# A change to a kernel

A Trainium2 kernel in Tile for eight cores. Each change is traced through the code before it is run; then its result is given, and at the end why.

## The inputs

From the reference program:

~~~python
kernel_name = 'mk_seq_postln_d1_jaxref_r8_7c2ab9'
~~~

The reference program's inputs, by name, type and shape, before any split over the cores:

~~~text
L0_attn_x: bfloat16 [8, 256, 256]
L0_attn_Wq: bfloat16 [256, 256]
L0_attn_Wk: bfloat16 [64, 256]
L0_attn_Wv: bfloat16 [64, 256]
L0_attn_Wo: bfloat16 [256, 256]
L0_ffn_gate_w: bfloat16 [32, 256]
L0_ffn_w11: bfloat16 [32, 128, 256]
L0_ffn_w33: bfloat16 [32, 128, 256]
L0_ffn_w22: bfloat16 [32, 256, 128]
L0_ffn_sw1: bfloat16 [256, 256]
L0_ffn_sw2: bfloat16 [256, 256]
L0_ffn_sw3: bfloat16 [256, 256]
~~~

## The kernel

This version passes the check below. Lines that stand in the diff are not repeated here, as marked.

~~~python
import math
import ml_dtypes
import numpy as np
import concourse.bass as bass
import concourse.tile as tile
from concourse import mybir
ALL = ("core_a", "core_b", "hbm")
# ... lines 8 to 21 stand in the diff
        "L0_ffn_w11": (ALL, None, None),
# ... lines 23 to 66 stand in the diff
        omine = [cst.tile([128, 256], BF16, name=f"omine{c}") for c in range(2)]
# ... lines 68 to 137 stand in the diff
                    T.transpose(t[:, o:o + 128], w[:, 2 * p + el, dc * 128:(dc + 1) * 128], idb)
# ... lines 139 to 304 stand in the diff
        V.max(out=m8[:], in_=gm[:])
        pen = wk.tile([128, 8], F32, name="pen")
        V.tensor_scalar(out=pen[:], in0=gm[:], scalar1=m8[:, 3:4], scalar2=-1e30, op0=ALU.is_lt, op1=ALU.mult)
        ml = wk.tile([128, 32], F32, name="ml")
        V.tensor_tensor(out=ml[:].rearrange("p (g e) -> p g e", g=8), in0=lg[:].rearrange("p (g e) -> p g e", g=8),
# ... lines 310 to 390 stand in the diff
~~~

## The check

Each version is built for the chip and then run in the instruction-level simulator with its race detector on. The run must end, and the outputs must be finite and agree with the reference within bounds. A version can fail by a data race, a semaphore race, a deadlock, NaN or inf, wrong values, a read of memory that it has not written, or a refusal by the build. The simulator fills memory that was never written with NaN and refuses most reads of bytes that still belong to an earlier tile. Tile gives a tile its slot at its first write; tiles of one tag take their slots in the order in which the code first writes them, while other ready work may be reordered; a deadlock over slots is found when the kernel is built. The race detector takes semaphore waits and drains, with what follows from them, as order. Queue order serves between TensorE's matmuls and transposes, except in the row-tile case below; on another engine it does not order a compute instruction's write after an earlier compute instruction's read, whatever the distance. It also counts as data races, when nothing orders them, two engines on one PSUM bank and 32-partition quadrant, reads included; two matmuls from different row tiles of one tiling mode into one bank and quadrant; and two Pool instructions in which different Q7 cores both read or both write the same 16 partitions, the cores being counted from each operand's start partition. A wait on an engine's compute instruction covers its earlier compute instructions. Most reads of SBUF or PSUM bytes last written under another tensor's name are refused, padding included.

## Change 1, to the kernel above

~~~diff
--- before.py
+++ after.py
@@ -8,14 +8,15 @@
 F32 = mybir.dt.float32
 BF16 = mybir.dt.bfloat16
 F16 = mybir.dt.float16
+U16 = mybir.dt.uint16
 ACT = mybir.ActivationFunctionType
 ALU = mybir.AluOpType
 AX = mybir.AxisListType
 PSUM = bass.MemoryType.PSUM
 H, G, D, S = 16, 4, 16, 256
-NLO = 8
-NEG = -30000.0
+NEG = -1e30
 GROUPS = [list(range(8))]
+NPB = ml_dtypes.bfloat16
 def input_shard_spec():
     return {
         "L0_attn_x": (ALL, None, None),
@@ -23,44 +24,49 @@
         "L0_ffn_w33": (ALL, None, None),
         "L0_ffn_w22": (ALL, None, None),
     }
+def expert_of(m):
+    n, q = m // 4, m % 4
+    p, r = n // 4, n % 4
+    return (2 * r + q // 2) * 4 + 2 * p + q % 2
 def _tables():
-    slopes = (2.0 ** (-8.0 / H)) ** np.arange(1, H + 1)
     p = np.arange(128)[:, None]
     j = np.arange(128)[None, :]
     off = np.sqrt(128.0 + p - j)
-    diag = np.sqrt(np.maximum(p - j, 0))
-    bias = np.zeros((128, H, 256), np.float64)
-    for h in range(H):
-        bias[:, h, :128] = -slopes[h] * off
-        bias[:, h, 128:] = np.where(j <= p, -slopes[h] * diag, NEG)
-    hi = bias.astype(np.float16)
-    lo = (bias - hi.astype(np.float64))[:, :NLO].astype(np.float16)
+    diag = np.where(j <= p, np.sqrt(np.maximum(p - j, 0)), 0)
+    dist = np.concatenate([off, diag], axis=1)
+    hi = np.zeros((128, 4, 256), NPB)
+    lo = np.zeros((128, 4, 256), NPB)
+    for k in range(4):
+        b = -(2.0 ** (-(k + 1) / 2)) * dist
+        hi[:, k] = b.astype(NPB)
+        lo[:, k] = (b - hi[:, k].astype(np.float64)).astype(NPB)
+        hi[:, k, 128:] = np.where(j <= p, hi[:, k, 128:].astype(np.float64), NEG).astype(NPB)
+    tab = np.stack([hi, lo], axis=1).reshape(128, -1).view(np.uint16)
     eye = np.eye(128)
-    idents = np.concatenate(
-        [eye.astype(ml_dtypes.bfloat16).view(np.uint16), eye.astype(np.float16).view(np.uint16)], axis=1
-    )
-    row = np.arange(128) % 64
-    qm = -(row >= 32).astype(np.float32)
-    km = -((row // 16) % 2).astype(np.float32)
-    masks = np.stack([qm, km], axis=1).astype(np.float32)
-    sel = np.zeros((32, 32, 128), np.float32)
-    for e in range(32):
-        sel[e, e] = 1.0
-    return hi, lo, idents, masks, sel.astype(ml_dtypes.bfloat16)
+    qm = -(np.arange(128) % 32 >= 16).astype(np.float32)
+    ids = np.concatenate(
+        [eye.astype(NPB).view(np.uint16), eye.astype(np.float16).view(np.uint16),
+         np.stack([qm, qm], axis=1).astype(np.float32).view(np.uint16)], axis=1)
+    sel = np.zeros((128, 8, 128), np.float32)
+    for rnd in range(2):
+        for k in range(4):
+            for q in range(4):
+                sel[32 * k + expert_of(16 * rnd + 4 * k + q), 4 * rnd + q] = 1.0
+    return tab, ids, sel.astype(NPB).reshape(128, -1)
 def kernel(tc, ins, outs):
     nc = tc.nc
-    out = outs[0]
-    hi, lo, idents, masks, sel = _tables()
-    c_bias = nc.inline_tensor(hi.reshape(128, -1), name="c_bias")
-    c_lo = nc.inline_tensor(lo.reshape(128, -1), name="c_lo")
-    c_id = nc.inline_tensor(idents, name="c_id")
-    c_mask = nc.inline_tensor(masks, name="c_mask")
-    c_sel = nc.inline_tensor(sel.reshape(32, -1), name="c_sel")
+    tab, ids, sel = _tables()
+    consts = dict(
+        tab=nc.inline_tensor(tab, name="c_tab"),
+        ids=nc.inline_tensor(np.ascontiguousarray(ids), name="c_ids"),
+        sel=nc.inline_tensor(sel, name="c_sel"),
+    )
     with (
         tc.tile_pool(name="cst", bufs=1) as cst,
         tc.tile_pool(name="wk", bufs=2) as wk,
-        tc.tile_pool(name="big", bufs=3, space=PSUM) as big,
-        tc.tile_pool(name="yp", bufs=1, space=PSUM) as yp,
+        tc.tile_pool(name="psa", bufs=3, space=PSUM) as psa,
+        tc.tile_pool(name="pss", bufs=1, space=PSUM) as pss,
+        tc.tile_pool(name="psy", bufs=1, space=PSUM) as psy,
     ):
         mine = [cst.tile([128, 1536], BF16, name=f"mine{p}") for p in range(2)]
         every = [cst.tile([128, 8, 1536], BF16, name=f"every{p}") for p in range(2)]
@@ -68,70 +74,122 @@
         oall = [cst.tile([128, 8, 256], BF16, name=f"oall{c}") for c in range(2)]
         with tc.collective(
             replica_groups=GROUPS, shared_outs=[t[:] for t in every + oall], sems=4
-        ) as cc:
-            _body(tc, nc, ins, out, cst, wk, big, yp, cc, mine, every, omine, oall,
-                  c_bias, c_lo, c_id, c_mask, c_sel)
-def _body(tc, nc, ins, out, cst, wk, big, yp, cc, mine, every, omine, oall,
-          c_bias, c_lo, c_id, c_mask, c_sel):
-    V, A, P, T = nc.vector, nc.scalar, nc.gpsimd, nc.tensor
-    def load(shape, dt, name, src, eng):
-        t = cst.tile(shape, dt, name=name)
-        eng.dma_start(out=t[:], in_=src)
-        return t
-    rows = lambda a: a.rearrange("(c p) d -> p c d", p=128)
-    xs = load([128, 2, 256], BF16, "xs", rows(ins["L0_attn_x"][0, :, :]), nc.sync)
-    ids = load([128, 256], mybir.dt.uint16, "ids", c_id[:, :], nc.scalar)
-    wq = load([128, 2, 256], BF16, "wq", rows(ins["L0_attn_Wq"][:, :]), nc.sync)
-    wkv = cst.tile([128, 256], BF16, name="wkv")
-    nc.scalar.dma_start(out=wkv[0:64, :], in_=ins["L0_attn_Wk"][:, :])
-    nc.sync.dma_start(out=wkv[64:128, :], in_=ins["L0_attn_Wv"][:, :])
-    msk = load([128, 2], F32, "msk", c_mask[:, :], nc.scalar)
-    w11 = load([128, 4, 256], BF16, "w11", ins["L0_ffn_w11"].rearrange("e i d -> i e d"), nc.sync)
-    w33 = load([128, 4, 256], BF16, "w33", ins["L0_ffn_w33"].rearrange("e i d -> i e d"), nc.gpsimd)
-    w22 = load([128, 4, 2, 128], BF16, "w22", ins["L0_ffn_w22"].rearrange("e (c p) i -> p e c i", p=128), nc.sync)
-    bias = load([128, H, 256], F16, "bias", c_bias[:, :].rearrange("p (h k) -> p h k", h=H), nc.scalar)
-    blo = load([128, NLO, 256], F16, "blo", c_lo[:, :].rearrange("p (h k) -> p h k", h=NLO), nc.gpsimd)
-    wo = load([128, 2, 256], BF16, "wo", rows(ins["L0_attn_Wo"][:, :]), nc.sync)
-    gw = load([32, 256], BF16, "gw", ins["L0_ffn_gate_w"][:, :], nc.gpsimd)
-    sw1 = load([128, 2, 256], BF16, "sw1", rows(ins["L0_ffn_sw1"][:, :]), nc.sync)
-    sw3 = load([128, 2, 256], BF16, "sw3", rows(ins["L0_ffn_sw3"][:, :]), nc.gpsimd)
-    sw2 = load([128, 2, 256], BF16, "sw2", rows(ins["L0_ffn_sw2"][:, :]), nc.sync)
-    sl = load([32, 32, 128], BF16, "sl", c_sel[:, :].rearrange("p (e k) -> p e k", e=32), nc.gpsimd)
-    idb = ids[:, 0:128].bitcast(BF16)
-    idh = ids[:, 128:256].bitcast(F16)
-    nhalf = cst.tile([128, 1], F32, name="nhalf")
-    P.memset(nhalf[:], -0.5)
-    def ps(shape, dt):
-        return big.tile(shape, dt, name="ps", tag="ps")
-    xT = cst.tile([128, 2, 256], BF16, name="xT")
-    t = ps([128, 2, 256], BF16)
-    for dc in range(2):
+        ) as cc, tc.manual_schedule():
+            Body(tc, nc, ins, outs[0], cst, wk, psa, pss, psy, cc, mine, every, omine, oall, consts).run()
+class Body:
+    def __init__(self, tc, nc, ins, out, cst, wk, psa, pss, psy, cc, mine, every, omine, oall, consts):
+        self.__dict__.update(locals())
+    def a(self, shape, dt):
+        return self.psa.tile(shape, dt, name="pa", tag="pa")
+    def s(self, shape, dt):
+        return self.pss.tile(shape, dt, name="pb", tag="pb")
+    def y(self, shape, dt):
+        return self.psy.tile(shape, dt, name="py", tag="py")
+    def loads(self):
+        nc, cst, ins, consts = self.nc, self.cst, self.ins, self.consts
+        def load(shape, dt, name, src, eng):
+            t = cst.tile(shape, dt, name=name)
+            eng.dma_start(out=t[:], in_=src)
+            return t
+        rows = lambda a: a.rearrange("(c p) d -> p c d", p=128)
+        self.xs = load([128, 2, 256], BF16, "xs", rows(ins["L0_attn_x"][0, :, :]), nc.sync)
+        ids = load([128, 260], U16, "ids", consts["ids"][:, :], nc.scalar)
+        self.wq = load([128, 2, 256], BF16, "wq", rows(ins["L0_attn_Wq"][:, :]), nc.sync)
+        self.wkv = cst.tile([128, 256], BF16, name="wkv")
+        nc.scalar.dma_start(out=self.wkv[0:64, :], in_=ins["L0_attn_Wk"][:, :])
+        nc.sync.dma_start(out=self.wkv[64:128, :], in_=ins["L0_attn_Wv"][:, :])
+        self.tab = load([128, 2, 4, 256], BF16, "tab", consts["tab"].bitcast(BF16)[:, :].rearrange("p (l j k) -> p l j k", l=2, j=4), nc.scalar)
+        self.w33 = load([128, 4, 256], BF16, "w33", ins["L0_ffn_w33"].rearrange("e i d -> i e d"), nc.gpsimd)
+        self.w11 = load([128, 4, 256], BF16, "w11", ins["L0_ffn_w11"].rearrange("e i d -> i e d"), nc.sync)
+        self.w22 = load([128, 4, 2, 128], BF16, "w22", ins["L0_ffn_w22"].rearrange("e (c p) i -> p e c i", p=128), nc.scalar)
+        self.wo = load([128, 2, 256], BF16, "wo", rows(ins["L0_attn_Wo"][:, :]), nc.gpsimd)
+        self.sw1 = load([128, 2, 256], BF16, "sw1", rows(ins["L0_ffn_sw1"][:, :]), nc.gpsimd)
+        self.sw3 = load([128, 2, 256], BF16, "sw3", rows(ins["L0_ffn_sw3"][:, :]), nc.gpsimd)
+        self.sw2 = load([128, 2, 256], BF16, "sw2", rows(ins["L0_ffn_sw2"][:, :]), nc.gpsimd)
+        self.gw = load([32, 256], BF16, "gw", ins["L0_ffn_gate_w"][:, :], nc.gpsimd)
+        self.sel = load([128, 8, 128], BF16, "sel", consts["sel"][:, :].rearrange("p (e k) -> p e k", e=8), nc.gpsimd)
+        self.idb = ids[:, 0:128].bitcast(BF16)
+        self.idh = ids[:, 128:256].bitcast(F16)
+        self.qm = ids[:, 256:258].bitcast(F32)
+    def consts_and_warmup(self):
+        nc, cst = self.nc, self.cst
+        nc.scalar.preload_act_table(ACT.Exp)
+        z = cst.tile([128, 512], BF16, name="zero")
+        nc.vector.memset(z[:], 0.0)
+        t = self.y([128, 512], F32)
+        for _ in range(6):
+            nc.tensor.matmul(t[:], z[:, 0:128], z[:], start=True, stop=True)
+        self.nhalf = cst.tile([128, 1], F32, name="nhalf")
+        nc.gpsimd.memset(self.nhalf[:], -0.5)
+        self.idg = [self.idb]
+        for g in range(1, 4):
+            t = cst.tile([128, 128], BF16, name=f"idg{g}")
+            nc.gpsimd.tensor_scalar(out=t[:], in0=self.idb, scalar1=float(4.0 ** -g), scalar2=None, op0=ALU.mult)
+            self.idg.append(t[:])
+    def prep(self):
+        nc, cst = self.nc, self.cst
+        T, V, A = nc.tensor, nc.vector, nc.scalar
+        idb = self.idb
+        self.xT = cst.tile([128, 2, 256], BF16, name="xT")
+        t = self.s([128, 2, 256], BF16)
+        for dc in range(2):
+            for c in range(2):
+                T.transpose(t[:, dc, c * 128:(c + 1) * 128], self.xs[:, c, dc * 128:(dc + 1) * 128], idb)
+        V.tensor_copy(self.xT[:], t[:])
+        self.wkx = cst.tile([128, 2, 4, 8, 16], BF16, name="wkx")
+        self.wvT = cst.tile([128, 2, 64], BF16, name="wvT")
+        t = self.a([128, 2, 128], BF16)
+        for dc in range(2):
+            T.transpose(t[:, dc, :], self.wkv[:, dc * 128:(dc + 1) * 128], idb)
+        tq = self.a([128, 2, 256], BF16)
+        for dc in range(2):
+            for c in range(2):
+                T.transpose(tq[:, dc, c * 128:(c + 1) * 128], self.wq[:, c, dc * 128:(dc + 1) * 128], idb)
+        for dc in range(2):
+            V.tensor_copy(self.wkx[:, dc], t[:, dc, 0:64].rearrange("p (g x) -> p g x", g=4).unsqueeze(2).to_broadcast([128, 4, 8, 16]))
+        self.wqx = cst.tile([128, 2, 16, 2, 16], BF16, name="wqx")
+        src = tq[:].rearrange("p dc (h x) -> p dc h x", h=16)
+        A.mul(self.wqx[:, :, :, 0, :], src, 0.25)
+        V.tensor_scalar(out=self.wqx[:, :, :, 1, :], in0=src, scalar1=0.25, scalar2=None, op0=ALU.mult)
+        A.copy(self.wvT[:], t[:, :, 64:128])
+        self.qA = [cst.tile([128, 4, 128], BF16, name=f"qA{c}") for c in range(2)]
+        self.kH = cst.tile([128, 4, 256], BF16, name="kH")
+        self.kL = cst.tile([128, 4, 256], BF16, name="kL")
+        self.va = cst.tile([128, 2, 4, 33], BF16, name="va")
+        V.memset(self.va[:, :, :, 16:17], 1.0)
+    def project(self, c):
+        nc, xT = self.nc, self.xT
+        T, V, A = nc.tensor, nc.vector, nc.scalar
+        cs = slice(c * 128, (c + 1) * 128)
+        t = self.a([128, 2, 4, 128], F32)
+        for g in range(4):
+            for dc in range(2):
+                T.matmul(t[:, 0, g, :], self.wkx[:, dc, g].rearrange("p r x -> p (r x)"), xT[:, dc, cs], start=dc == 0, stop=dc == 1)
+        for g in range(4):
+            for dc in range(2):
+                T.matmul(t[:, 1, g, :], self.wqx[:, dc, 4 * g:4 * g + 4].rearrange("p h c x -> p (h c x)"), xT[:, dc, cs], start=dc == 0, stop=dc == 1)
+        yield
+        A.copy(self.kH[:, :, cs], t[:, 0])
+        V.tensor_sub(self.kL[:, :, cs], t[:, 0], self.kH[:, :, cs])
+        yield
+        hiq = self.wk.tile([128, 4, 128], BF16, name="hiq")
+        A.copy(hiq[:], t[:, 1])
+        V.scalar_tensor_tensor(out=self.qA[c][:], in0=hiq[:], scalar=self.qm, in1=t[:, 1], op0=ALU.mult, op1=ALU.add)
+        yield
+    def values(self):
+        nc = self.nc
+        t = self.s([128, 2, 64], F32)
         for c in range(2):
-            T.transpose(t[:, dc, c * 128:(c + 1) * 128], xs[:, c, dc * 128:(dc + 1) * 128], idb)
-    V.tensor_copy(xT[:], t[:])
-    wqT = cst.tile([128, 2, 256], BF16, name="wqT")
-    wkvT = cst.tile([128, 2, 128], BF16, name="wkvT")
-    t = ps([128, 2, 256], BF16)
-    for dc in range(2):
-        for c in range(2):
-            T.transpose(t[:, dc, c * 128:(c + 1) * 128], wq[:, c, dc * 128:(dc + 1) * 128], idb)
-    A.mul(wqT[:], t[:], 0.25)
-    t = ps([128, 2, 128], BF16)
-    for dc in range(2):
-        T.transpose(t[:, dc, :], wkv[:, dc * 128:(dc + 1) * 128], idb)
-    V.tensor_copy(wkvT[:], t[:])
-    wqx = cst.tile([128, 2, 8, 2, 4, 16], BF16, name="wqx")
-    wkx = cst.tile([128, 2, 4, 2, 4, 16], BF16, name="wkx")
-    for dc in range(2):
-        for c in range(4):
-            src = wqT[:, dc, :].rearrange("p (j h x) -> p (j h) x", j=8, h=2).unsqueeze(2).to_broadcast([128, 16, 4, 16])
-            dst = wqx[:, dc].rearrange("p j h c x -> p (j h) c x")
-        V.tensor_copy(dst, src)
-        srck = wkvT[:, dc, 0:64].rearrange("p (g x) -> p g x", g=4).unsqueeze(2).to_broadcast([128, 4, 8, 16])
-        V.tensor_copy(wkx[:, dc].rearrange("p g h c x -> p g (h c) x"), srck)
-    def shard_piece(p):
-        t = ps([128, 1536], BF16)
-        for i, w in enumerate((w11, w33)):
+            for dc in range(2):
+                nc.tensor.matmul(t[:, c, :], self.xT[:, dc, c * 128:(c + 1) * 128], self.wvT[:, dc, :], start=dc == 0, stop=dc == 1)
+        v = t[:].rearrange("p c (g x) -> p c g x", g=4)
+        nc.vector.tensor_copy(self.va[:, :, :, 0:16], v)
+        nc.vector.tensor_sub(self.va[:, :, :, 17:33], v, self.va[:, :, :, 0:16])
+    def shard_piece(self, p):
+        nc, idb = self.nc, self.idb
+        T = nc.tensor
+        t = self.a([128, 1536], BF16)
+        for i, w in enumerate((self.w11, self.w33)):
             for el in range(2):
                 for dc in range(2):
                     o = i * 512 + el * 256 + dc * 128
@@ -139,166 +197,134 @@
         for el in range(2):
             for c in range(2):
                 o = 1024 + el * 256 + c * 128
-                T.transpose(t[:, o:o + 128], w22[:, 2 * p + el, c, :], idb)
-        V.tensor_copy(mine[p][:, 0:768], t[:, 0:768])
-        A.copy(mine[p][:, 768:1536], t[:, 768:1536])
-        return cc.remote_dma_broadcast_einops(
-            every[p][:], mine[p][:], remote_sem=cc.sems[p], repeat="R p c -> S p R c")
-    incs = []
-    qT = [None, None]
-    kT = [None, None]
-    va = [None, None]
-    def project(c):
-        ts_ = slice(c * 128, (c + 1) * 128)
-        qT[c] = cst.tile([128, 8, 128], BF16, name=f"qT{c}")
-        kT[c] = cst.tile([128, 4, 128], BF16, name=f"kT{c}")
-        va[c] = cst.tile([128, 4, 33], BF16, name=f"va{c}")
-        t = ps([128, 8, 128], F32)
-        for j in range(8):
-            for dc in range(2):
-                T.matmul(t[:, j, :], wqx[:, dc, j].rearrange("p h c x -> p (h c x)"), xT[:, dc, ts_], start=dc == 0, stop=dc == 1)
-        hiq = wk.tile([128, 8, 128], BF16, name="hiq")
-        A.copy(hiq[:], t[:])
-        V.scalar_tensor_tensor(out=qT[c][:], in0=hiq[:], scalar=msk[:, 0:1], in1=t[:], op0=ALU.mult, op1=ALU.add)
-        t = ps([128, 6, 128], F32)
-        for g in range(4):
-            for dc in range(2):
-                T.matmul(t[:, g, :], wkx[:, dc, g].rearrange("p h c x -> p (h c x)"), xT[:, dc, ts_], start=dc == 0, stop=dc == 1)
-        hik = wk.tile([128, 4, 128], BF16, name="hik")
-        A.copy(hik[:], t[:, 0:4, :])
-        V.scalar_tensor_tensor(out=kT[c][:], in0=hik[:], scalar=msk[:, 1:2], in1=t[:, 0:4, :], op0=ALU.mult, op1=ALU.add)
-        for dc in range(2):
-            T.matmul(t[:, 4, 0:64], xT[:, dc, ts_], wkvT[:, dc, 64:128], start=dc == 0, stop=dc == 1)
-        vp = t[:, 4, 0:64].rearrange("p (g x) -> p g x", g=4)
-        V.memset(va[c][:, :, 32:33], 1.0)
-        V.tensor_copy(va[c][:, :, 0:16], vp)
-        V.tensor_sub(va[c][:, :, 16:32], vp, va[c][:, :, 0:16])
-    project(0)
-    incs.append(shard_piece(0))
-    project(1)
-    incs.append(shard_piece(1))
-    pT = [None, None]
-    def scores(c):
+                T.transpose(t[:, o:o + 128], self.w22[:, 2 * p + el, c, :], idb)
+        yield
+        m = self.mine[p]
+        nc.vector.tensor_copy(m[:, 0:1024], t[:, 0:1024])
+        nc.scalar.copy(m[:, 1024:1536], t[:, 1024:1536])
+        self.incs.append(self.cc.remote_dma_broadcast_einops(
+            self.every[p][:], m[:], remote_sem=self.cc.sems[p], repeat="R p c -> S p R c"))
+        yield
+    def scores(self, c, sset):
+        T = self.nc.tensor
+        n = 4 if c == 0 else 2
+        w = 128 * (c + 1)
+        ks = slice(128, 256) if c == 0 else slice(0, 256)
+        kk = slice(0, 128) if c == 0 else slice(0, 256)
+        tiles = [self.a([128, 2, n, w], F32) for _ in range(2)]
+        bank = lambda j: tiles[j // 2][:, j % 2]
+        for i in range(n):
+            g = sset * n + i
+            for l in range(2 if g < 3 else 1):
+                for j in range(4):
+                    T.matmul(bank(j)[:, i, :], self.idg[g], self.tab[:, l, j, ks], start=(i == 0 and l == 0), stop=False)
+        for i in range(n):
+            g = sset * n + i
+            for l, k in enumerate((self.kH, self.kL)):
+                for j in range(4):
+                    r = slice(32 * j, 32 * j + 32)
+                    T.matmul(bank(j)[:, i, :], self.qA[c][r, g, :], k[r, g, kk], start=False, stop=(i == n - 1 and l == 1))
+        return bank
+    def softmax(self, c, sset, bank, evac_act):
+        nc = self.nc
+        T, V, A = nc.tensor, nc.vector, nc.scalar
+        n = 4 if c == 0 else 2
         nk = c + 1
-        nb = 8 // nk
-        pt = [cst.tile([128, H, 128], F16, name=f"pT{c}_{k}") for k in range(nk)]
-        nmax = cst.tile([128, H], F32, name=f"nmax{c}")
-        for b in range(H // nb):
-            s = ps([128, 2, nb // 2, nk * 128], F32)
-            ksl = slice(128, 256) if c == 0 else slice(0, 256)
-            for par in range(2):
-                hsl = slice(b * nb + par, (b + 1) * nb, 2)
-                low = b * nb < NLO
-                T.matmul(s[:, par], idh, bias[:, hsl, ksl], start=True, stop=False)
-                if low:
-                    T.matmul(s[:, par], idh, blo[:, hsl, ksl], start=False, stop=False)
-            for i in range(nb // 2):
-                for par in range(2):
-                    h = b * nb + 2 * i + par
-                    r = slice(64 * par, 64 * par + 64)
-                    for k in range(nk):
-                        T.matmul(s[:, par, i, k * 128:(k + 1) * 128], qT[c][r, h // 2, :], kT[k][r, h // 4, :],
-                                 start=False, stop=(i == nb // 2 - 1 and k == nk - 1))
-            nm = nmax[:, b * nb:(b + 1) * nb]
-            V.tensor_reduce(out=nm.rearrange("p (a i) -> p a i", a=2), in_=s[:], axis=AX.X, op=ALU.max, negate=True)
-            pr = wk.tile([128, nb, nk * 128], F16, name="pr", tag="pr")
-            for i in range(nb // 2):
-                for par in range(2):
-                    A.activation(out=pr[:, 2 * i + par, :], in_=s[:, par, i, :], func=ACT.Exp,
-                                 bias=nm[:, par * (nb // 2) + i:par * (nb // 2) + i + 1], scale=1.0)
-            tp = ps([128, nk, nb, 128], F16)
-            for i in range(nb):
-                for k in range(nk):
-                    T.transpose(tp[:, k, i, :], pr[:, i, k * 128:(k + 1) * 128], idh)
+        late = None
+        for j in range(4):
+            nm = self.wk.tile([128, n], F32, name="nm", bufs=4)
+            V.tensor_reduce(out=nm[:], in_=bank(j), axis=AX.X, op=ALU.max, negate=True)
+            yield
+            pr = self.wk.tile([128, n, nk, 128], F16, name="pr", bufs=3)
+            for i in range(n):
+                A.activation(out=pr[:, i].rearrange("p k q -> p (k q)"), in_=bank(j)[:, i, :], func=ACT.Exp, bias=nm[:, i:i + 1], scale=1.0)
+            if late is not None:
+                self.p_out(c, sset, *late, evac_act)
+            late = (j, pr)
+            yield
+        self.p_out(c, sset, *late, evac_act)
+        yield
+    def p_out(self, c, sset, j, pr, evac_act):
+        n, nk = (4, 1) if c == 0 else (2, 2)
+        tp = self.y([128, n, nk, 128], F16)
+        for i in range(n):
             for k in range(nk):
-                V.tensor_copy(pt[k][:, b * nb:(b + 1) * nb, :], tp[:, k])
-        pT[c] = pt
-    x1f = [None, None]
-    x1T = [None, None]
-    cb = [None, None]
-    woT = cst.tile([128, 2, 256], BF16, name="woT")
-    t = ps([128, 2, 256], BF16)
-    for kc in range(2):
-        for dc in range(2):
-            T.transpose(t[:, kc, dc * 128:(dc + 1) * 128], wo[:, dc, kc * 128:(kc + 1) * 128], idb)
-    A.copy(woT[:], t[:])
-    s1T = cst.tile([128, 2, 2, 256], BF16, name="s1T")
-    s2T = cst.tile([128, 2, 256], BF16, name="s2T")
-    gwT = cst.tile([128, 2, 32], BF16, name="gwT")
-    def prep_shared():
-        t = ps([128, 7, 256], BF16)
-        for w, sw in enumerate((sw1, sw3)):
-            for dc in range(2):
-                for ic in range(2):
-                    T.transpose(t[:, 2 * w + dc, ic * 128:(ic + 1) * 128], sw[:, ic, dc * 128:(dc + 1) * 128], idb)
-        for ic in range(2):
-            for dc in range(2):
-                T.transpose(t[:, 4 + ic, dc * 128:(dc + 1) * 128], sw2[:, dc, ic * 128:(ic + 1) * 128], idb)
-        for dc in range(2):
-            T.transpose(t[:, 6, dc * 32:(dc + 1) * 32], gw[:, dc * 128:(dc + 1) * 128], idb[0:32, 0:32])
-        A.copy(s1T[:].rearrange("p w c i -> p (w c) i"), t[:, 0:4, :])
-        V.tensor_copy(s2T[:], t[:, 4:6, :])
-        V.tensor_copy(gwT[:], t[:, 6, 0:64].rearrange("p (c e) -> p c e", c=2))
-    def rstd_of(mv):
-        ve = wk.tile([128, 1], F32, name="ve")
-        V.tensor_scalar(out=ve[:], in0=mv[:, 1:2], scalar1=1e-5, scalar2=None, op0=ALU.add)
-        rs = wk.tile([128, 1], F32, name="rs")
-        P.tensor_tensor(out=rs[:], in0=ve[:], in1=nhalf[:], op=ALU.pow)
+                self.nc.tensor.transpose(tp[:, i, k, :], pr[:, i, k, :], self.idh)
+        dst = self.pT[c][:, j, n * sset:n * sset + n]
+        if evac_act:
+            self.nc.scalar.copy(dst, tp[:])
+        else:
+            self.nc.vector.tensor_copy(dst, tp[:])
+    def rstd_of(self, mv):
+        ve = self.wk.tile([128, 1], F32, name="ve")
+        self.nc.vector.tensor_scalar(out=ve[:], in0=mv[:, 1:2], scalar1=1e-5, scalar2=None, op0=ALU.add)
+        rs = self.wk.tile([128, 1], F32, name="rs")
+        self.nc.gpsimd.tensor_tensor(out=rs[:], in0=ve[:], in1=self.nhalf[:], op=ALU.pow)
         return rs
-    def finish_attn(c):
-        o = ps([128, 2, 8, 64], F32)
+    def chain(self, c):
+        nc, wk, cst, idb = self.nc, self.wk, self.cst, self.idb
+        T, V, A = nc.tensor, nc.vector, nc.scalar
+        o = self.s([128, H, 17], F32)
         for h in range(H):
             for k in range(c + 1):
-                T.matmul(o[:, h // 8, h % 8, 0:33], pT[c][k][:, h, :], va[k][:, h // 4, :], start=k == 0, stop=k == c)
-        ov = o[:].rearrange("p a b x -> p (a b) x")
+                pt = self.pT[c][:, h % 4, h // 4, k, :]
+                T.matmul(o[:, h, :], pt, self.va[:, k, h // 4, 0:17], start=(h == 0 and k == 0), stop=False)
+                T.matmul(o[:, h, 0:16], pt, self.va[:, k, h // 4, 17:33], start=False, stop=(h == H - 1 and k == c))
+        yield
         rs = wk.tile([128, H], F32, name="rsum")
-        V.reciprocal(rs[:], ov[:, :, 32])
-        oc = wk.tile([128, H, 16], F32, name="oc")
-        V.tensor_reduce(out=oc[:], in_=ov[:, :, 0:32].rearrange("p h (l x) -> p h x l", l=2), axis=AX.X, op=ALU.add)
+        V.reciprocal(rs[:], o[:, :, 16])
         on = wk.tile([128, H, 16], F32, name="on")
-        V.tensor_mul(on[:], oc[:], rs[:].unsqueeze(2).to_broadcast([128, H, 16]))
+        V.tensor_mul(on[:], o[:, :, 0:16], rs[:].unsqueeze(2).to_broadcast([128, H, 16]))
         oh = wk.tile([128, 2, 256], BF16, name="oh")
         onf = on[:].rearrange("p h x -> p (h x)")
         V.tensor_copy(oh[:, 0, :], onf)
         V.tensor_sub(oh[:, 1, :], onf, oh[:, 0, :])
-        t = ps([128, 4, 128], BF16)
+        yield
+        t = self.s([128, 4, 128], BF16)
         for hl in range(2):
             for kc in range(2):
                 T.transpose(t[:, 2 * hl + kc, :], oh[:, hl, kc * 128:(kc + 1) * 128], idb)
+        yield
         oT = wk.tile([128, 4, 128], BF16, name="oT")
         V.tensor_copy(oT[:], t[:])
-        hp = ps([128, 256], F32)
-        T.matmul(hp[:], idb, xs[:, c, :], start=True, stop=False)
-        for hl in range(2):
-            for kc in range(2):
-                T.matmul(hp[:], oT[:, 2 * hl + kc, :], woT[:, kc, :], start=False, stop=(hl == 1 and kc == 1))
+        yield
+        hp = self.s([128, 256], F32)
+        T.matmul(hp[:], idb, self.xs[:, c, :], start=True, stop=False)
+        for q in range(4):
+            T.matmul(hp[:], oT[:, q, :], self.woT[:, q % 2, :], start=False, stop=q == 3)
+        yield
         st = wk.tile([128, 6], F32, name="st")
         V.bn_stats(out=st[:], in_=hp[:])
         mv = wk.tile([128, 2], F32, name="mv")
         V.bn_aggr(out=mv[:], in_=st[:])
-        rstd = rstd_of(mv)
-        xf = cst.tile([128, 256], F32, name=f"x1f{c}")
+        rstd = self.rstd_of(mv)
+        yield
+        xh = cst.tile([128, 2, 256], BF16, name=f"x1h{c}")
+        V.tensor_scalar(out=xh[:, 0, :], in0=hp[:], scalar1=mv[:, 0:1], scalar2=rstd[:], op0=ALU.subtract, op1=ALU.mult)
+        xf = wk.tile([128, 256], F32, name="x1f")
         V.tensor_scalar(out=xf[:], in0=hp[:], scalar1=mv[:, 0:1], scalar2=rstd[:], op0=ALU.subtract, op1=ALU.mult)
-        xh = cst.tile([128, 2, 256], BF16, name=f"x1h{c}")
-        A.copy(xh[:, 0, :], xf[:])
+        x1T = self.x1T[c]
+        t = self.s([128, 4, 128], BF16)
+        for dc in range(2):
+            T.transpose(t[:, dc, :], xh[:, 0, dc * 128:(dc + 1) * 128], idb)
+        yield
+        V.tensor_copy(x1T[:, 0:2, :], t[:, 0:2, :])
         V.tensor_sub(xh[:, 1, :], xf[:], xh[:, 0, :])
-        t = ps([128, 4, 128], BF16)
-        for hl in range(2):
-            for dc in range(2):
-                T.transpose(t[:, 2 * hl + dc, :], xh[:, hl, dc * 128:(dc + 1) * 128], idb)
-        x1T[c] = cst.tile([128, 4, 128], BF16, name=f"x1T{c}")
-        V.tensor_copy(x1T[c][:], t[:])
-        x1f[c] = xh
-    def gate(c):
-        lp = ps([128, 32], F32)
+        self.x1h[c] = xh
+        yield "x1"
+        for dc in range(2):
+            T.transpose(t[:, 2 + dc, :], xh[:, 1, dc * 128:(dc + 1) * 128], idb)
+        yield
+        V.tensor_copy(x1T[:, 2:4, :], t[:, 2:4, :])
+        yield
+        lp = self.s([128, 32], F32)
         for q in range(4):
-            T.matmul(lp[:], x1T[c][:, q, :], gwT[:, q % 2, :], start=q == 0, stop=q == 3)
+            T.matmul(lp[:], x1T[:, q, :], self.gwT[:, q % 2, :], start=q == 0, stop=q == 3)
+        yield
+        th = wk.tile([128, 32], F32, name="th")
+        A.activation(out=th[:], in_=lp[:], func=ACT.Tanh, scale=0.5)
         lg = wk.tile([128, 32], F32, name="lg")
         V.tensor_copy(lg[:], lp[:])
-        th = wk.tile([128, 32], F32, name="th")
-        A.activation(out=th[:], in_=lp[:], func=ACT.Tanh, scale=0.5)
-        sg = wk.tile([128, 32], F32, name="sgm")
-        V.tensor_scalar(out=sg[:], in0=th[:], scalar1=0.5, scalar2=0.5, op0=ALU.mult, op1=ALU.add)
         gm = wk.tile([128, 8], F32, name="gm")
         V.tensor_reduce(out=gm[:], in_=lg[:].rearrange("p (g e) -> p g e", g=8), axis=AX.X, op=ALU.max)
         m8 = wk.tile([128, 8], F32, name="m8")
@@ -310,81 +336,209 @@
                         in1=pen[:].unsqueeze(2).to_broadcast([128, 8, 4]), op=ALU.add)
         n8 = wk.tile([128, 8], F32, name="n8")
         V.max(out=n8[:], in_=ml[:])
+        sg = wk.tile([128, 32], F32, name="sgm")
+        V.tensor_scalar(out=sg[:], in0=th[:], scalar1=0.5, scalar2=0.5, op0=ALU.mult, op1=ALU.add)
         w = wk.tile([128, 32], F32, name="w")
         ws = wk.tile([128, 1], F32, name="ws")
         V.scalar_tensor_tensor(out=w[:], in0=ml[:], scalar=n8[:, 5:6], in1=sg[:], op0=ALU.is_ge, op1=ALU.mult, accum_out=ws[:])
         wr = wk.tile([128, 1], F32, name="wr")
         V.reciprocal(wr[:], ws[:])
-        cf = wk.tile([128, 32], BF16, name="cf")
-        V.tensor_scalar(out=cf[:], in0=w[:], scalar1=wr[:], scalar2=2.5, op0=ALU.mult, op1=ALU.mult)
-        t = ps([32, 128], BF16)
-        T.transpose(t[:], cf[:], idb)
-        cT = wk.tile([32, 128], BF16, name="cT")
+        cf = wk.tile([128, 4, 32], BF16, name="cf")
+        V.tensor_scalar(out=cf[:], in0=w[:].unsqueeze(1).to_broadcast([128, 4, 32]), scalar1=wr[:], scalar2=2.5, op0=ALU.mult, op1=ALU.mult)
+        yield
+        t = self.s([128, 128], BF16)
+        T.transpose(t[:], cf[:].rearrange("p r e -> p (r e)"), idb)
+        yield
+        cT = wk.tile([128, 128], BF16, name="cT")
         V.tensor_copy(cT[:], t[:])
-        cb[c] = cst.tile([128, 32, 128], BF16, name=f"cb{c}")
-        for b in range(4):
-            t = ps([128, 8, 128], F32)
-            for e in range(8):
-                T.matmul(t[:, e, :], sl[:, 8 * b + e, :], cT[:], start=True, stop=True)
-            A.copy(cb[c][:, 8 * b:8 * b + 8, :], t[:])
-    def moe(c, pieces):
-        xT1 = x1T[c]
-        y = yp.tile([128, 256], F32, name="y", tag="y")
-        T.matmul(y[:], idb, x1f[c][:, 0, :], start=True, stop=False)
-        T.matmul(y[:], idb, x1f[c][:, 1, :], start=False, stop=False)
-        def up(gu, i, w1, w3):
+        self.cT[c] = cT
+        yield "c"
+    def spread(self, c, rnd):
+        T, A = self.nc.tensor, self.nc.scalar
+        tiles = [self.a([128, 2, 4, 128], F32) for _ in range(2)]
+        for q in range(4):
+            for k in range(4):
+                r = slice(32 * k, 32 * k + 32)
+                T.matmul(tiles[k // 2][:, k % 2, q, :], self.sel[r, 4 * rnd + q, :], self.cT[c][r, :], start=q == 0, stop=q == 3)
+        for i in range(2):
+            A.copy(self.cb[c][:, 4 * rnd + 2 * i:4 * rnd + 2 * i + 2], tiles[i][:])
+    def prep_shared(self):
+        nc, idb = self.nc, self.idb
+        T = nc.tensor
+        t = self.a([128, 7, 256], BF16)
+        for w, sw in enumerate((self.sw1, self.sw3)):
             for dc in range(2):
-                T.matmul(gu[:, 0, i, :], w1[dc], xT1[:, dc, :], start=dc == 0, stop=dc == 1)
+                for ic in range(2):
+                    T.transpose(t[:, 2 * w + dc, ic * 128:(ic + 1) * 128], sw[:, ic, dc * 128:(dc + 1) * 128], idb)
+        for ic in range(2):
             for dc in range(2):
-                T.matmul(gu[:, 1, i, :], w3[dc], xT1[:, dc, :], start=dc == 0, stop=dc == 1)
-        def act(gu, n, cbv):
-            sgt = wk.tile([128, 4, 128], BF16, name="sgt", bufs=3)
-            A.activation(out=sgt[:, 0:n, :], in_=gu[:, 0, 0:n, :], func=ACT.Silu)
-            h2 = wk.tile([128, 4, 128], BF16, name="h2", bufs=3)
-            V.tensor_mul(h2[:, 0:n, :], sgt[:, 0:n, :], gu[:, 1, 0:n, :])
-            if cbv is None:
-                return h2
-            h3 = wk.tile([128, 4, 128], BF16, name="h3", bufs=3)
-            V.tensor_mul(h3[:].rearrange("p (r e) t -> p r e t", r=2), h2[:].rearrange("p (r e) t -> p r e t", r=2), cbv)
-            return h3
-        gu = ps([128, 2, 4, 128], F32)
-        for ic in range(2):
-            up(gu, ic, [s1T[:, 0, dc, ic * 128:(ic + 1) * 128] for dc in range(2)],
-               [s1T[:, 1, dc, ic * 128:(ic + 1) * 128] for dc in range(2)])
-        h2 = act(gu, 2, None)
-        for ic in range(2):
-            T.matmul(y[:], h2[:, ic, :], s2T[:, ic, :], start=False, stop=False)
-        for p in pieces:
-            ev = every[p]
-            for r in range(4):
-                gu = ps([128, 2, 4, 128], F32)
-                for q in range(4):
-                    rk, el = 2 * r + q // 2, q % 2
-                    up(gu, q, [ev[:, rk, el * 256 + dc * 128:el * 256 + dc * 128 + 128] for dc in range(2)],
-                       [ev[:, rk, 512 + el * 256 + dc * 128:512 + el * 256 + dc * 128 + 128] for dc in range(2)])
-                cbv = cb[c][:, 8 * r:8 * r + 8, :].rearrange("p (r e) t -> p r e t", r=2)[:, :, 2 * p:2 * p + 2, :]
-                h3 = act(gu, 4, cbv)
-                for q in range(4):
-                    rk, el = 2 * r + q // 2, q % 2
-                    T.matmul(y[:], h3[:, q, :], ev[:, rk, 1024 + el * 256:1024 + el * 256 + 256],
-                             start=False, stop=(p == pieces[-1] and r == 3 and q == 3))
-        st = wk.tile([128, 6], F32, name="st")
+                T.transpose(t[:, 4 + ic, dc * 128:(dc + 1) * 128], self.sw2[:, dc, ic * 128:(ic + 1) * 128], idb)
+        for dc in range(2):
+            T.transpose(t[:, 6, dc * 32:(dc + 1) * 32], self.gw[:, dc * 128:(dc + 1) * 128], idb[0:32, 0:32])
+        yield
+        nc.vector.tensor_copy(self.s1T[:].rearrange("p w c i -> p (w c) i"), t[:, 0:4, :])
+        nc.scalar.copy(self.s2T[:], t[:, 4:6, :])
+        nc.scalar.copy(self.gwT[:], t[:, 6, 0:64].rearrange("p (c e) -> p c e", c=2))
+        yield
+    def prep_wo(self):
+        t = self.a([128, 2, 256], BF16)
+        for kc in range(2):
+            for dc in range(2):
+                self.nc.tensor.transpose(t[:, kc, dc * 128:(dc + 1) * 128], self.wo[:, dc, kc * 128:(kc + 1) * 128], self.idb)
+        self.nc.scalar.copy(self.woT[:], t[:])
+    def up(self, c, n):
+        nc, wk = self.nc, self.wk
+        T, V, A = nc.tensor, nc.vector, nc.scalar
+        xT1 = self.x1T[c]
+        gu = self.a([128, 2, 4, 128], F32)
+        ne = 2 if n < 0 else 4
+        for w in range(2):
+            for q in range(ne):
+                for dc in range(2):
+                    if n < 0:
+                        wt = self.s1T[:, w, dc, q * 128:(q + 1) * 128]
+                    else:
+                        p, r = n // 4, n % 4
+                        o = w * 512 + (q % 2) * 256 + dc * 128
+                        wt = self.every[p][:, 2 * r + q // 2, o:o + 128]
+                    T.matmul(gu[:, w, q, :], wt, xT1[:, dc, :], start=dc == 0, stop=dc == 1)
+        sgt = wk.tile([128, 4, 128], BF16, name="sgt", bufs=3)
+        A.activation(out=sgt[:, 0:ne, :], in_=gu[:, 0, 0:ne, :], func=ACT.Silu)
+        h2 = wk.tile([128, 4, 128], BF16, name="h2", bufs=6)
+        V.tensor_mul(h2[:, 0:ne, :], sgt[:, 0:ne, :], gu[:, 1, 0:ne, :])
+        return h2
+    def scale(self, c, n, h2):
+        h3 = self.wk.tile([128, 4, 128], BF16, name="h3", bufs=3)
+        self.nc.vector.tensor_mul(h3[:], h2[:], self.cb[c][:, n])
+        return h3
+    def down(self, y, n, h):
+        T = self.nc.tensor
+        if n < 0:
+            for ic in range(2):
+                T.matmul(y[:], h[:, ic, :], self.s2T[:, ic, :], start=False, stop=False)
+            return
+        p, r = n // 4, n % 4
+        for q in range(4):
+            o = 1024 + (q % 2) * 256
+            T.matmul(y[:], h[:, q, :], self.every[p][:, 2 * r + q // 2, o:o + 256], start=False, stop=(n == 7 and q == 3))
+    def residual(self, c):
+        y = self.y([128, 256], F32)
+        self.nc.tensor.matmul(y[:], self.idb, self.x1h[c][:, 0, :], start=True, stop=False)
+        self.nc.tensor.matmul(y[:], self.idb, self.x1h[c][:, 1, :], start=False, stop=False)
+        return y
+    def finish(self, c, y):
+        nc, wk, cc = self.nc, self.wk, self.cc
+        V = nc.vector
+        st = wk.tile([128, 6], F32, name="st2")
         V.bn_stats(out=st[:], in_=y[:])
-        mv = wk.tile([128, 2], F32, name="mv")
+        mv = wk.tile([128, 2], F32, name="mv2")
         V.bn_aggr(out=mv[:], in_=st[:])
-        rstd = rstd_of(mv)
-        V.tensor_scalar(out=omine[c][:], in0=y[:], scalar1=mv[:, 0:1], scalar2=rstd[:], op0=ALU.subtract, op1=ALU.mult)
-        inc = cc.remote_dma_broadcast_einops(oall[c][:], omine[c][:], remote_sem=cc.sems[2 + c], repeat="R p c -> S p R c")
-        cc.wait_inc(cc.sems[2 + c], inc, acquire=[oall[c][:]])
-        nc.sync.dma_start(out=out[:, c * 128:(c + 1) * 128, :].rearrange("r p d -> p r d"), in_=oall[c][:])
-    scores(0)
-    finish_attn(0)
-    prep_shared()
-    gate(0)
-    scores(1)
-    finish_attn(1)
-    gate(1)
-    for p in range(2):
-        cc.wait_inc(cc.sems[p], incs[p], acquire=[every[p][:]])
-    moe(0, (0, 1))
-    moe(1, (0, 1))
+        rstd = self.rstd_of(mv)
+        V.tensor_scalar(out=self.omine[c][:], in0=y[:], scalar1=mv[:, 0:1], scalar2=rstd[:], op0=ALU.subtract, op1=ALU.mult)
+        oall = self.oall[c]
+        inc = cc.remote_dma_broadcast_einops(oall[:], self.omine[c][:], remote_sem=cc.sems[2 + c], repeat="R p c -> S p R c")
+        cc.wait_inc(cc.sems[2 + c], inc, acquire=[oall[:]])
+        nc.sync.dma_start(out=self.out[:, c * 128:(c + 1) * 128, :].rearrange("r p d -> p r d"), in_=oall[:])
+    def run(self):
+        nc, cst = self.nc, self.cst
+        self.incs = []
+        self.x1h, self.cT = [None, None], [None, None]
+        self.pT = [cst.tile([128, 4, 4, c + 1, 128], F16, name=f"pT{c}") for c in range(2)]
+        self.x1T = [cst.tile([128, 4, 128], BF16, name=f"x1T{c}") for c in range(2)]
+        self.cb = [cst.tile([128, 8, 4, 128], BF16, name=f"cb{c}") for c in range(2)]
+        self.woT = cst.tile([128, 2, 256], BF16, name="woT")
+        self.s1T = cst.tile([128, 2, 2, 256], BF16, name="s1T")
+        self.s2T = cst.tile([128, 2, 256], BF16, name="s2T")
+        self.gwT = cst.tile([128, 2, 32], BF16, name="gwT")
+        end = object()
+        def step(g, n=1):
+            for _ in range(n):
+                if next(g, end) is end:
+                    return False
+            return True
+        def drain(g):
+            while step(g):
+                pass
+        self.loads()
+        self.consts_and_warmup()
+        self.prep()
+        drain(self.project(0))
+        bank = self.scores(0, 0)
+        sm = self.softmax(0, 0, bank, False)
+        step(sm)
+        p1 = self.project(1)
+        step(p1)
+        step(sm)
+        step(p1)
+        step(sm)
+        step(p1, 2)
+        self.values()
+        sp0 = self.shard_piece(0)
+        step(sp0)
+        step(sm)
+        step(sp0, 2)
+        step(sm, 2)
+        sp1 = self.shard_piece(1)
+        step(sp1)
+        step(sm, 2)
+        step(sp1, 2)
+        drain(sm)
+        for p in range(2):
+            self.cc.wait_inc(self.cc.sems[p], self.incs[p], acquire=[self.every[p][:]])
+        self.prep_wo()
+        ps = self.prep_shared()
+        step(ps)
+        ch = self.chain(0)
+        step(ch)
+        step(ps)
+        bank = self.scores(1, 0)
+        sm = self.softmax(1, 0, bank, True)
+        while step(sm):
+            step(ch)
+        bank = self.scores(1, 1)
+        sm = self.softmax(1, 1, bank, True)
+        while step(sm):
+            step(ch)
+        nc.scalar.preload_act_table(ACT.Silu)
+        h = {-1: self.up(0, -1)}
+        step(ch, 2)
+        y = self.residual(0)
+        h[0] = self.up(0, 0)
+        step(ch, 2)
+        h[1] = self.up(0, 1)
+        drain(ch)
+        h[2] = self.up(0, 2)
+        self.spread(0, 0)
+        self.down(y, -1, h[-1])
+        self.spread(0, 1)
+        ch = self.chain(1)
+        k = 0
+        seq = [(0, n) for n in range(3, 8)] + [(1, n) for n in range(-1, 8)]
+        pend = [(0, n) for n in range(3)]
+        hs = {(0, n): h[n] for n in range(3)}
+        ys = {0: y}
+        h3 = {}
+        done_chain = False
+        def retire():
+            c, n = pend.pop(0)
+            hh = hs.pop((c, n))
+            if n >= 0:
+                hh = self.scale(c, n, hh)
+            if n == -1:
+                ys[c] = self.residual(c)
+            self.down(ys[c], n, hh)
+            if n == 7:
+                self.finish(c, ys[c])
+        for c, n in seq:
+            if c == 1 and n == -1:
+                drain(ch)
+            hs[(c, n)] = self.up(c, n)
+            if c == 1 and n == 0:
+                self.spread(1, 0)
+                self.spread(1, 1)
+            pend.append((c, n))
+            if len(pend) > 2:
+                retire()
+            step(ch, 3)
+        while pend:
+            retire()
~~~

### Trace

1. Hunks in order.
 - Header and `_tables`: `NEG` becomes -1e30; tables become `tab` (bf16 hi/lo for 4 slopes), `ids` (two identities plus a mask), `sel` (128 rows).
 - Pools: `psa` 3, `pss` 1, `psy` 1; the body becomes a class under `tc.manual_schedule()`.
 - Loads, warm-up, `prep`, `project`, `values`: new `wkx`, `wqx`, `kH`, `kL`, `qA`, `va`, `idg`.
 - `shard_piece`, `scores`, `softmax`, `p_out`: new row tiling (32 rows), generators.
 - `chain` and `spread` replace attention finish and gate; `up`, `scale`, `down`, `residual`, `finish` replace `moe`; `run` interleaves them. The waits on `every` move earlier.

2. PSUM space. The largest `pa` tile is `[128, 2, 4, 128]` F32 = 4096 bytes, 2 banks; three slots take 6. `[128, 7, 256]` BF16 is 3584 bytes and also fits 2. `pb` at most 1088 bytes (16*17*4), 1 bank. `py` at most 2048 bytes, 1 bank. Total 8, exactly the eight banks.

3. Tables. Is the bias of head h = 4g+j right? The slope is 2^(-(4g+j+1)/2) = 2^(-(j+1)/2) * 4^-g. `hi[:, k]` holds the first factor and `idg[g]` the second, exact in bf16. `lo` is computed before the mask enters `hi`, and is 0 at masked places. -1e30 * 4^-3 is finite, and products with identity zeros are zero, so no inf arises. Group 3 drops `lo`: error at most about 0.177 * 2^-9 ≈ 3.4e-4, near what the fp16 table without `lo` left on heads 8 and up. `ids` is 128+128+4 = 260 columns, matching the load; `qm` starts at byte 512, aligned.

4. Projections. `wqx[:, dc, 4g:4g+4]` gives rows h,c,x: 32 rows per head, 16 twice. `qm` is -1 where row%32 >= 16, so `qA` holds q-hi in 16 rows and q-lo in the next 16. `wkx` replicates k eight times; `kH` and `kL` are hi and residual. Head j's 32 rows against both give (hi+lo)(kH+kL). `T.matmul(t[:, 0, g, :]...start=dc == 0` clears bits over the bank for each g, but group g-1 is finished and its data stays; sound. `tensor_sub` takes one PSUM and one SBUF input.

5. Scores and row tiles. Can different row tiles meet in one bank? `bank = lambda j: tiles[j // 2][:, j % 2]`: n*w is 4*128 or 2*256, 512 fp32 either way, so bank j is a whole bank. Rows `32 * j` write only bank j. The bias matmuls use all 128 rows, another tiling mode, and come earlier in TensorE order. Flags: `start=(i == 0 and l == 0)` clears the bank once; i=1 finds clear bits and overwrites, l=1 adds, QK adds. That is the PSUM page of the Trainium skill's idiom of one first_mm per bank with disjoint columns.

6. Softmax and slots, c=0. Two `pa` tiles A0, A1 are live. `step(p1)` writes a third. Its last reads are issued by `step(p1, 2)` before `step(sp0)` writes the next. `step(sm)` then does exp j=1, ending A0's use. `step(sp0, 2)` frees that piece; `sp1` needs one slot while A1 lives. Never four live tiles. `py`: `p_out` writes `tp` and evacuates it before the next `tp` in code order; the warm-up tile has no access after its six matmuls. No cycle.

7. Do `pT` places match? Write `pT[c][:, j, n*sset : ...]`, shape `[n, c+1, 128]`; for c=1 the two sets cover g 0–1 and 2–3. Read `pT[c][:, h % 4, h // 4, k, :]`. All written before `chain(c)`: `drain(sm)` precedes `chain(0)`, and both loops precede `chain(1)`.

8. `chain` accumulation. `o` is 1088 bytes in one bank. One start at h=0,k=0; each later h's 0:17 overwrites on clear bits, then 17:33 of `va` adds onto 0:16. Column 16 sums the ones from `V.memset(self.va[:, :, :, 16:17], 1.0)`. `values` fills 0:16 and 17:33. For k=1 all add. Correct.

9. Does `chain(0)` reach `x1T` and `x1h` before `up` and `residual` use them? It has 14 yields. One step precedes the loops; each softmax has 9 yields. After the first loop it stands at yield 10, and the second loop exhausts it. So `self.up(0, -1)` and `residual(0)` come after every write. `woT`, `s1T`, `gwT` are issued by `prep_wo` and the second `step(ps)`, before yield 5 and 11. One question remains for chain(1): five trips with `step(ch, 3)` give 15 steps, and `drain(ch)` guards (1,-1).

10. `pss` has one slot: `o`, `t`, `hp`, `t`, `lp`, `t` are each read out before the next is written, and the second pair of transposes into x1's `t` precedes `lp`. `chain(1)` starts after `drain(ch)`. No overlap.

11. Gate spread. `cf` repeats 32 experts four times, so `cT` row 32k+e is expert e. `sel[32*k + expert_of(16*rnd+4*k+q), 4*rnd+q]` selects it. Output bank k, column block q, goes to `cb[c][:, 4*rnd+k]`. For n=5, q=3: p=1, r=1, expert (2+1)*4+2+1 = 15; `up` reads rank 2r+q//2 = 3, local expert 2p+1 = 3, again 15. Each row tile has its own bank; start only at q=0, the rest overwrite clear bits.

12. MoE order. `pend` starts with 3 entries; each trip appends one and retires one, so 4 `h2` are live against `bufs=6`. The trip (1,1) retires (0,7) and calls `finish(0)`; (1,2) retires (1,-1), whose `residual(1)` takes the single `py` slot after `finish(0)` has issued the last read of y. At n<0 only `h2[:, 0:2]` is written and `down` reads only ic 0,1. `spread(1, ...)` precedes any `scale(1, n)`.

13. Collective. Both `incs` are appended by `step(sp0, 2)` and `step(sp1, 2)` before `self.cc.wait_inc`, on all cores alike. `acquire` names each `every[p]`, before the first `up` with n>=0. `finish` uses `sems[2 + c]`, distinct per c. No wait precedes its own sends.

14. Two engines on one bank: A and V both read `tq`, `t` in `prep`, and `lp`. These are Tile-tracked tiles of one tensor; Tile serializes same-bank pairs of engines, and `manual_schedule` is taken to fix order, not to remove waits; how it works inside is not printed. `up` has A on `gu[:, 0]` and V on `gu[:, 1]`, separate banks. Pool gets only SBUF operands, all starting at partition 0.

15. Weighing: no fault found. The riskiest new access is the four-row-tile matmul set in `scores` and `spread`, closed by `bank(j)` and `tiles[k // 2][:, k % 2, q, :]` giving each row tile a bank. The residual risk lies in builder calls such as `preload_act_table` and `bitcast` on an inline tensor, and in slot order. The forecast is that the version passes.

Verdict before the run: it passes the check (chance of passing: 83 in 100).

### Result

The version passed the check.

## Why change 1 passed

A near version read memory that it had not written, or went out of bounds:

~~~text
concourse.bass_interp.WorkerFailure: Worker process crashed during simulation: 3 (exit code 1), 4 (exit code 1), 7 (exit code 1), 8 (exit code 1)
Worker 3 raised RuntimeError: Attempt to read data for sbuf tensor gwT_131 (id: 23) accessed memory that's uninitialized
(The other workers' errors are in this exception's `raised`, and on stderr.)
~~~

From that version to this one:

~~~diff
--- before.py
+++ after.py
@@ -487,16 +487,13 @@
             self.cc.wait_inc(self.cc.sems[p], self.incs[p], acquire=[self.every[p][:]])
         self.prep_wo()
+        ps = self.prep_shared()
+        step(ps)
         ch = self.chain(0)
         step(ch)
+        step(ps)
         bank = self.scores(1, 0)
         sm = self.softmax(1, 0, bank, True)
-        alive = True
-        while step(ch) and step(sm):
-            pass
-        drain(sm)
-        ps = self.prep_shared()
-        step(ps)
-        step(ch)
-        step(ps)
+        while step(sm):
+            step(ch)
         bank = self.scores(1, 1)
         sm = self.softmax(1, 1, bank, True)
~~~

The near version differs only in the order in which `run` steps its generators. `chain` reads `self.gwT` in the `lp` matmuls, which lie between its tenth and eleventh yields. Only the second step of `prep_shared` writes that tile, by `nc.scalar.copy(self.gwT[:], ...)`.

In the near version, `while step(ch) and step(sm)` advanced the chain before the softmax on each trip. One earlier `step(ch)` had reached yield 1. `softmax` yields 9 times, so its step first returns False on trip 10, after the chain has already taken step 11. That step issues the `lp` matmuls, while `ps = self.prep_shared()` stands below the loop. The message names exactly this tile: `gwT_131` "accessed memory that's uninitialized".

Here `step(ps)` is called twice before `scores(1, 0)`, so `gwT`, `s1T` and `s2T` are written while the chain stands at yield 1. `while step(sm): step(ch)` then makes 9 chain steps and stops at yield 10; the `lp` matmuls come in the next loop. The two early `step(ps)` calls alone put the write first, without depending on the yield counts. The new loop alone would not: the near version has a `step(ch)` between its two `step(ps)` calls, and from yield 10 that step would issue the `lp` matmuls before the second `step(ps)` writes `gwT`. The deciding rule comes from the message and the check: most reads of memory never written are refused, the `lp` matmuls' read of `gwT` among them. Tile can only order a reader after a write that the code has already issued.

The trace in hindsight. Step 9 decided it: 14 chain yields, 9 softmax yields, yield 10 after the first loop, and `gwT` issued before yield 11 all recount correctly. It did not stress that a chain step from yield 10, issued before the second `step(ps)`, would read an unwritten tile.

Step 3 is false in "about 0.177 * 2^-9 ≈ 3.4e-4": bf16 spacing between 0.125 and 0.25 is 2^-10, so rounding there can reach 2^-11, about 4.9e-4. The result shows that the total error stays within the check's bounds.

Step 14 rested on a guess about `manual_schedule`; the pass shows no race reported in this version. Step 15's doubts about `preload_act_table` and `bitcast` are settled for build and simulation. On a chip: not run.

To carry over. When generators are interleaved by hand, count the yields up to the first read of each shared tile and check that its writer's step is issued earlier; in a `while step(a) and step(b)` loop, `a` takes one extra step when `b` ends first.
